# Two-slot staging buffer for the embedding rows between the ScalarE copy and the block-diagonal DMAs

A Trainium2 kernel in raw Bass, reviewed for correctness before it was run.

## The reference

~~~python
import numpy as np
import jax
import jax.numpy as jnp
def _softmax(x, axis=-1):
    return jax.nn.softmax(x, axis=axis)
def _gelu(x):
    return jax.nn.gelu(x, approximate=True)
def _silu(x):
    return jax.nn.silu(x)
def _sigmoid(x):
    return jax.nn.sigmoid(x)
def _layernorm(x, axis=-1, eps=1e-05):
    m = jnp.mean(x, axis=axis, keepdims=True)
    v = jnp.var(x, axis=axis, keepdims=True)
    return (x - m) / jnp.sqrt(v + eps)
def _scatter_add(tgt, idx, src, axis=0):
    return tgt.at[idx].add(src)
def _segment_sum(src, seg, n):
    return jax.ops.segment_sum(src, seg, n)
kernel_name = 'mk_dlrm_tower_d1_rec_r8_baf3f6'
def setup_inputs(seed: int=0):
    np.random.seed(seed)
    _w = jnp.asarray
    def _rec_inputs():
        import jax
        import jax.numpy as jnp
        _tk = jax.random.key(seed)
        dense_ctx = jax.random.normal(jax.random.fold_in(_tk, 190), (512, 16), jnp.float32)
        ids = jnp.stack([jax.random.randint(jax.random.fold_in(_tk, 200 + f), (512,), 0, v, jnp.int32) for f, v in enumerate([125000, 1250, 125000, 125000, 1000, 1000, 1000, 12500, 125000, 125000, 125000, 1000, 1250, 12500, 125000, 125000, 1000, 1250, 12500, 1250, 1250, 1250, 12500, 125000, 12500, 12500, 1000, 1250, 1000, 12500, 1000, 1000, 125000, 125000, 1000, 1250, 125000, 12500, 12500])], axis=1)
        tbl_0 = 0.05 * jax.random.normal(jax.random.fold_in(_tk, 500 + 0), (125000, 16), jnp.float32)
        tbl_1 = 0.05 * jax.random.normal(jax.random.fold_in(_tk, 500 + 1), (1250, 16), jnp.float32)
        tbl_2 = 0.05 * jax.random.normal(jax.random.fold_in(_tk, 500 + 2), (125000, 16), jnp.float32)
        tbl_3 = 0.05 * jax.random.normal(jax.random.fold_in(_tk, 500 + 3), (125000, 16), jnp.float32)
        tbl_4 = 0.05 * jax.random.normal(jax.random.fold_in(_tk, 500 + 4), (1000, 16), jnp.float32)
        tbl_5 = 0.05 * jax.random.normal(jax.random.fold_in(_tk, 500 + 5), (1000, 16), jnp.float32)
        tbl_6 = 0.05 * jax.random.normal(jax.random.fold_in(_tk, 500 + 6), (1000, 16), jnp.float32)
        tbl_7 = 0.05 * jax.random.normal(jax.random.fold_in(_tk, 500 + 7), (12500, 16), jnp.float32)
        tbl_8 = 0.05 * jax.random.normal(jax.random.fold_in(_tk, 500 + 8), (125000, 16), jnp.float32)
        tbl_9 = 0.05 * jax.random.normal(jax.random.fold_in(_tk, 500 + 9), (125000, 16), jnp.float32)
        tbl_10 = 0.05 * jax.random.normal(jax.random.fold_in(_tk, 500 + 10), (125000, 16), jnp.float32)
        tbl_11 = 0.05 * jax.random.normal(jax.random.fold_in(_tk, 500 + 11), (1000, 16), jnp.float32)
        tbl_12 = 0.05 * jax.random.normal(jax.random.fold_in(_tk, 500 + 12), (1250, 16), jnp.float32)
        tbl_13 = 0.05 * jax.random.normal(jax.random.fold_in(_tk, 500 + 13), (12500, 16), jnp.float32)
        tbl_14 = 0.05 * jax.random.normal(jax.random.fold_in(_tk, 500 + 14), (125000, 16), jnp.float32)
        tbl_15 = 0.05 * jax.random.normal(jax.random.fold_in(_tk, 500 + 15), (125000, 16), jnp.float32)
        tbl_16 = 0.05 * jax.random.normal(jax.random.fold_in(_tk, 500 + 16), (1000, 16), jnp.float32)
        tbl_17 = 0.05 * jax.random.normal(jax.random.fold_in(_tk, 500 + 17), (1250, 16), jnp.float32)
        tbl_18 = 0.05 * jax.random.normal(jax.random.fold_in(_tk, 500 + 18), (12500, 16), jnp.float32)
        tbl_19 = 0.05 * jax.random.normal(jax.random.fold_in(_tk, 500 + 19), (1250, 16), jnp.float32)
        tbl_20 = 0.05 * jax.random.normal(jax.random.fold_in(_tk, 500 + 20), (1250, 16), jnp.float32)
        tbl_21 = 0.05 * jax.random.normal(jax.random.fold_in(_tk, 500 + 21), (1250, 16), jnp.float32)
        tbl_22 = 0.05 * jax.random.normal(jax.random.fold_in(_tk, 500 + 22), (12500, 16), jnp.float32)
        tbl_23 = 0.05 * jax.random.normal(jax.random.fold_in(_tk, 500 + 23), (125000, 16), jnp.float32)
        tbl_24 = 0.05 * jax.random.normal(jax.random.fold_in(_tk, 500 + 24), (12500, 16), jnp.float32)
        tbl_25 = 0.05 * jax.random.normal(jax.random.fold_in(_tk, 500 + 25), (12500, 16), jnp.float32)
        tbl_26 = 0.05 * jax.random.normal(jax.random.fold_in(_tk, 500 + 26), (1000, 16), jnp.float32)
        tbl_27 = 0.05 * jax.random.normal(jax.random.fold_in(_tk, 500 + 27), (1250, 16), jnp.float32)
        tbl_28 = 0.05 * jax.random.normal(jax.random.fold_in(_tk, 500 + 28), (1000, 16), jnp.float32)
        tbl_29 = 0.05 * jax.random.normal(jax.random.fold_in(_tk, 500 + 29), (12500, 16), jnp.float32)
        tbl_30 = 0.05 * jax.random.normal(jax.random.fold_in(_tk, 500 + 30), (1000, 16), jnp.float32)
        tbl_31 = 0.05 * jax.random.normal(jax.random.fold_in(_tk, 500 + 31), (1000, 16), jnp.float32)
        tbl_32 = 0.05 * jax.random.normal(jax.random.fold_in(_tk, 500 + 32), (125000, 16), jnp.float32)
        tbl_33 = 0.05 * jax.random.normal(jax.random.fold_in(_tk, 500 + 33), (125000, 16), jnp.float32)
        tbl_34 = 0.05 * jax.random.normal(jax.random.fold_in(_tk, 500 + 34), (1000, 16), jnp.float32)
        tbl_35 = 0.05 * jax.random.normal(jax.random.fold_in(_tk, 500 + 35), (1250, 16), jnp.float32)
        tbl_36 = 0.05 * jax.random.normal(jax.random.fold_in(_tk, 500 + 36), (125000, 16), jnp.float32)
        tbl_37 = 0.05 * jax.random.normal(jax.random.fold_in(_tk, 500 + 37), (12500, 16), jnp.float32)
        tbl_38 = 0.05 * jax.random.normal(jax.random.fold_in(_tk, 500 + 38), (12500, 16), jnp.float32)
        _rk = jax.random.fold_in(_tk, 7)
        W_top1 = 0.0606339 * jax.random.normal(jax.random.fold_in(_tk, 801), (272, 512), jnp.float32)
        W_top2 = 0.0441942 * jax.random.normal(jax.random.fold_in(_tk, 802), (512, 256), jnp.float32)
        W_top3 = 0.0625 * jax.random.normal(jax.random.fold_in(_tk, 803), (256, 1), jnp.float32)
        b_top1 = jnp.zeros((512,), jnp.float32)
        b_top2 = jnp.zeros((256,), jnp.float32)
        return (dense_ctx, ids, tbl_0, tbl_1, tbl_2, tbl_3, tbl_4, tbl_5, tbl_6, tbl_7, tbl_8, tbl_9, tbl_10, tbl_11, tbl_12, tbl_13, tbl_14, tbl_15, tbl_16, tbl_17, tbl_18, tbl_19, tbl_20, tbl_21, tbl_22, tbl_23, tbl_24, tbl_25, tbl_26, tbl_27, tbl_28, tbl_29, tbl_30, tbl_31, tbl_32, tbl_33, tbl_34, tbl_35, tbl_36, tbl_37, tbl_38, W_top1, b_top1, W_top2, b_top2, W_top3)
    dense_ctx, ids, tbl_0, tbl_1, tbl_2, tbl_3, tbl_4, tbl_5, tbl_6, tbl_7, tbl_8, tbl_9, tbl_10, tbl_11, tbl_12, tbl_13, tbl_14, tbl_15, tbl_16, tbl_17, tbl_18, tbl_19, tbl_20, tbl_21, tbl_22, tbl_23, tbl_24, tbl_25, tbl_26, tbl_27, tbl_28, tbl_29, tbl_30, tbl_31, tbl_32, tbl_33, tbl_34, tbl_35, tbl_36, tbl_37, tbl_38, W_top1, b_top1, W_top2, b_top2, W_top3 = _rec_inputs()
    def _L0_rec_setup():
        import jax, jax.numpy as jnp
        import numpy as np
        NUM_FIELD = 39
        CIN_SIZE = [128, 128]
        EMBED_DIM = 16
        BATCH = 256
        key = jax.random.key(seed)
        k1, k2, k3 = jax.random.split(key, 3)
        x_emb = jax.random.normal(k1, (BATCH, NUM_FIELD, EMBED_DIM), dtype=jnp.float32)
        W0 = jax.random.normal(k2, (CIN_SIZE[0], NUM_FIELD * NUM_FIELD), dtype=jnp.float32) * 0.02
        W1 = jax.random.normal(k3, (CIN_SIZE[1], CIN_SIZE[0] * NUM_FIELD), dtype=jnp.float32) * 0.02
        return {'x_emb': x_emb, 'W0': W0, 'W1': W1}
    _L0_rec_all = _L0_rec_setup()
    _L0_rec_in = {k: v for k, v in _L0_rec_all.items() if k in ('W0', 'W1')}
    del _L0_rec_all
    return {'dense_ctx': dense_ctx, 'ids': ids, 'tbl_0': tbl_0, 'tbl_1': tbl_1, 'tbl_2': tbl_2, 'tbl_3': tbl_3, 'tbl_4': tbl_4, 'tbl_5': tbl_5, 'tbl_6': tbl_6, 'tbl_7': tbl_7, 'tbl_8': tbl_8, 'tbl_9': tbl_9, 'tbl_10': tbl_10, 'tbl_11': tbl_11, 'tbl_12': tbl_12, 'tbl_13': tbl_13, 'tbl_14': tbl_14, 'tbl_15': tbl_15, 'tbl_16': tbl_16, 'tbl_17': tbl_17, 'tbl_18': tbl_18, 'tbl_19': tbl_19, 'tbl_20': tbl_20, 'tbl_21': tbl_21, 'tbl_22': tbl_22, 'tbl_23': tbl_23, 'tbl_24': tbl_24, 'tbl_25': tbl_25, 'tbl_26': tbl_26, 'tbl_27': tbl_27, 'tbl_28': tbl_28, 'tbl_29': tbl_29, 'tbl_30': tbl_30, 'tbl_31': tbl_31, 'tbl_32': tbl_32, 'tbl_33': tbl_33, 'tbl_34': tbl_34, 'tbl_35': tbl_35, 'tbl_36': tbl_36, 'tbl_37': tbl_37, 'tbl_38': tbl_38, 'W_top1': W_top1, 'b_top1': b_top1, 'W_top2': W_top2, 'b_top2': b_top2, 'W_top3': W_top3, 'L0_rec_W0': _L0_rec_in['W0'], 'L0_rec_W1': _L0_rec_in['W1']}
def reference(dense_ctx, ids, tbl_0, tbl_1, tbl_2, tbl_3, tbl_4, tbl_5, tbl_6, tbl_7, tbl_8, tbl_9, tbl_10, tbl_11, tbl_12, tbl_13, tbl_14, tbl_15, tbl_16, tbl_17, tbl_18, tbl_19, tbl_20, tbl_21, tbl_22, tbl_23, tbl_24, tbl_25, tbl_26, tbl_27, tbl_28, tbl_29, tbl_30, tbl_31, tbl_32, tbl_33, tbl_34, tbl_35, tbl_36, tbl_37, tbl_38, W_top1, b_top1, W_top2, b_top2, W_top3, L0_rec_W0, L0_rec_W1):
    import jax
    import jax.numpy as jnp
    def _L0_rec_ref(x_emb, W0, W1):
        import jax, jax.numpy as jnp
        import numpy as np
        NUM_FIELD = 39
        CIN_SIZE = [128, 128]
        EMBED_DIM = 16
        BATCH = 256
        B, F, D = x_emb.shape
        x = x_emb
        outs = []
        for W in (W0, W1):
            last = x.shape[1]
            inter = (x[:, :, None, :] * x_emb[:, None, :, :]).reshape(B, last * F, D)
            x = jnp.einsum('bid,hi->bhd', inter, W)
            outs.append(x.sum(axis=-1))
        return jnp.concatenate(outs, axis=-1)
    e = jnp.stack([tbl_0[ids[:, 0]], tbl_1[ids[:, 1]], tbl_2[ids[:, 2]], tbl_3[ids[:, 3]], tbl_4[ids[:, 4]], tbl_5[ids[:, 5]], tbl_6[ids[:, 6]], tbl_7[ids[:, 7]], tbl_8[ids[:, 8]], tbl_9[ids[:, 9]], tbl_10[ids[:, 10]], tbl_11[ids[:, 11]], tbl_12[ids[:, 12]], tbl_13[ids[:, 13]], tbl_14[ids[:, 14]], tbl_15[ids[:, 15]], tbl_16[ids[:, 16]], tbl_17[ids[:, 17]], tbl_18[ids[:, 18]], tbl_19[ids[:, 19]], tbl_20[ids[:, 20]], tbl_21[ids[:, 21]], tbl_22[ids[:, 22]], tbl_23[ids[:, 23]], tbl_24[ids[:, 24]], tbl_25[ids[:, 25]], tbl_26[ids[:, 26]], tbl_27[ids[:, 27]], tbl_28[ids[:, 28]], tbl_29[ids[:, 29]], tbl_30[ids[:, 30]], tbl_31[ids[:, 31]], tbl_32[ids[:, 32]], tbl_33[ids[:, 33]], tbl_34[ids[:, 34]], tbl_35[ids[:, 35]], tbl_36[ids[:, 36]], tbl_37[ids[:, 37]], tbl_38[ids[:, 38]]], axis=1)
    z = _L0_rec_ref(e, L0_rec_W0, L0_rec_W1)
    z = z.reshape(z.shape[0], -1)
    h = jnp.concatenate([z, dense_ctx], axis=1)
    h = jnp.maximum(h @ W_top1 + b_top1, 0.0)
    h = jnp.maximum(h @ W_top2 + b_top2, 0.0)
    y = h @ W_top3
    return y
_drawn_inputs = setup_inputs
def setup_inputs(seed=0):
    import zlib
    import numpy as np
    out = dict(_drawn_inputs(seed))
    spreads = {'b_top1': (0.0, 0.1), 'b_top2': (0.0, 0.1)}
    factors = {'tbl_0': 8.0,
     'tbl_1': 8.0,
     'tbl_2': 8.0,
     'tbl_3': 8.0,
     'tbl_4': 8.0,
     'tbl_5': 8.0,
     'tbl_6': 8.0,
     'tbl_7': 8.0,
     'tbl_8': 8.0,
     'tbl_9': 8.0,
     'tbl_10': 8.0,
     'tbl_11': 8.0,
     'tbl_12': 8.0,
     'tbl_13': 8.0,
     'tbl_14': 8.0,
     'tbl_15': 8.0,
     'tbl_16': 8.0,
     'tbl_17': 8.0,
     'tbl_18': 8.0,
     'tbl_19': 8.0,
     'tbl_20': 8.0,
     'tbl_21': 8.0,
     'tbl_22': 8.0,
     'tbl_23': 8.0,
     'tbl_24': 8.0,
     'tbl_25': 8.0,
     'tbl_26': 8.0,
     'tbl_27': 8.0,
     'tbl_28': 8.0,
     'tbl_29': 8.0,
     'tbl_30': 8.0,
     'tbl_31': 8.0,
     'tbl_32': 8.0,
     'tbl_33': 8.0,
     'tbl_34': 8.0,
     'tbl_35': 8.0,
     'tbl_36': 8.0,
     'tbl_37': 8.0,
     'tbl_38': 8.0,
     'L0_rec_W1': 8.0}
    for name, (base, spread) in spreads.items():
        noise = np.random.default_rng([zlib.crc32(name.encode()), seed]).standard_normal(out[name].shape)
        drawn = base * np.exp(spread * noise) if base else spread * noise
        out[name] = jnp.asarray(drawn.astype(out[name].dtype))
    for name, factor in factors.items():
        out[name] = (out[name] * factor).astype(out[name].dtype)
    return out
~~~

## The kernel before

This version passed the check below.

~~~python
from contextlib import ExitStack
import numpy as np
import concourse.bass as bass
from concourse import mybir
F32 = mybir.dt.float32
F32R = mybir.dt.float32r
I32 = mybir.dt.int32
ALU = mybir.AluOpType
ACT = mybir.ActivationFunctionType
P = 128
B, F, D, H = 512, 39, 16, 128
M1, M2, DENSE = 512, 256, 16
TILES = B // P
CB = 512 // D
COLS = P // CB
NG, GB = 4, 8
GF = F + 1
CHUNKS = 6
LEFT = F * (F + 1) // 2 - CHUNKS * P
STEPS = 4
SLOTS = COLS * STEPS
SPLIT = 2 * F
PARTS = 3
PF = F // PARTS
LAST = STEPS - 1
LROWS = 96
def base_fields():
    extra = list(range(LEFT, LEFT + P - 3 * F))
    return [p % 32 for p in range(96)] + [32 + (p % 7) for p in range(21)] + extra
def pair_tables():
    base = base_fields()
    want = [CHUNKS * base.count(v) + (v < LEFT) for v in range(F)]
    out = [{v} | {(v + s) % F for s in range(1, F // 2 + 1)} for v in range(F)]
    while True:
        over = [v for v in range(F) if len(out[v]) > want[v]]
        if not over:
            break
        came, queue = {over[0]: None}, [over[0]]
        for v in queue:
            if len(out[v]) < want[v]:
                break
            for w in sorted(out[v]):
                if w not in came:
                    came[w] = v
                    queue.append(w)
        while came[v] is not None:
            out[came[v]].remove(v)
            out[v].add(came[v])
            v = came[v]
    left = {v: sorted(out[v] - {v})[0] for v in range(LEFT)}
    rest = {v: sorted(out[v] - ({left[v]} if v in left else set())) for v in range(F)}
    partner = [[rest[base[p]].pop(0) for p in range(P)] for _ in range(CHUNKS)]
    return partner, left
def t_uses(first):
    uses = [("emb", 0), ("base", 0)] if first else [("tr", -1), ("emb", 0), ("base", 0), ("xT", -2)]
    for c in range(COLS - 1):
        uses += [("base", c + 1)] + ([] if first and c == 0 else [("xT", c - 1)]) + [("tr", c)]
    return uses
T_FIRST, T_LATER, T_END = t_uses(True), t_uses(False), [("tr", -1), ("xT", -2), ("xT", -1)]
BEGIN = -5
Z_BEGIN = 5
def steps(tile):
    return range(BEGIN if tile is not None else 0, Z_BEGIN + 1 if isinstance(tile, int) else SLOTS + BEGIN)
def count(tile, per_tile, k):
    return k if tile is None else tile * per_tile + (per_tile + k)
def t_count(tile, use):
    if tile is None:
        return T_FIRST.index(use) + 1
    if use == ("tr", -2):
        return tile * len(T_LATER) + len(T_FIRST)
    uses = T_END if isinstance(tile, int) else T_LATER
    return tile * len(T_LATER) + (len(T_FIRST) + uses.index(use) + 1)
def build(nc, ids, dense_t, sel, ident, ones_col, w0a, w0b, w1, wt1, wt2, wt3, b1, b2, tables, out):
    ctx = ExitStack()
    with ctx:
        def sb(name, shape, dt=F32):
            return ctx.enter_context(nc.sbuf_tensor(name, shape, dt))
        def ps(name, shape):
            return ctx.enter_context(nc.psum_tensor(name, shape, F32))
        def sem(name):
            return ctx.enter_context(nc.semaphore(name))
        ids_sb = sb("ids_sb", [P, TILES * F], I32)
        idx = sb("idx", [P, F], I32)
        emb = sb("emb", [P, F * D])
        emb_split = sb("emb_split", [P, SPLIT, D])
        embT = sb("embT", [SPLIT, P, D], F32R)
        sel_r = sb("sel_r", [SPLIT, (CHUNKS + 2) * P], F32R)
        ident_sb = sb("ident_sb", [P, P])
        base_sb = sb("base_sb", [P, 2, 512])
        prod = sb("prod", [P, STEPS, 2, 512])
        prod_hi = sb("prod_hi", [P, STEPS, 2, 512], F32R)
        prod_lo = sb("prod_lo", [P, LAST, 2, 512], F32R)
        w0_hi = sb("w0_hi", [P, CHUNKS + 1, H], F32R)
        w0_lo = sb("w0_lo", [P, CHUNKS, H], F32R)
        w1_sb = sb("w1_sb", [P, F, H])
        x1_sb = sb("x1_sb", [P, 2, 512])
        x1T_hi = sb("x1T_hi", [P, COLS, NG, H], F32R)
        x1T_lo = sb("x1T_lo", [P, COLS, NG, H], F32R)
        e_rows = sb("e_rows", [P, NG, SPLIT])
        e_diag = [sb(f"e_diag{i}", [P, NG, 2, GB, GF], F32R) for i in range(COLS)]
        ones_sb = sb("ones_sb", [P, GB])
        gram_sb = sb("gram_sb", [P, GF, P])
        z1T = sb("z1T", [P, B])
        z2T = sb("z2T", [P, B])
        denseT = sb("denseT", [DENSE, B])
        wt1_sb = sb("wt1_sb", [P, 2, M1])
        wt1d_sb = sb("wt1d_sb", [DENSE, M1])
        wt2_sb = sb("wt2_sb", [P, M1 // P, M2])
        wt3_sb = sb("wt3_sb", [P, M2 // P])
        b1_sb = sb("b1_sb", [P, M1 // P])
        b2_sb = sb("b2_sb", [P, M2 // P])
        y_sb = sb("y_sb", [1, B])
        w0a_sb = prod[:, 0, :, :].rearrange("p a n -> p (a n)")[:, 0:(CHUNKS + 1) * H]
        w0b_sb = prod[:, 1, :, :].rearrange("p a n -> p (a n)")[:, 0:(CHUNKS + 1) * H]
        sel_sb = prod[0:SPLIT, 2, :, :].rearrange("p a n -> p (a n)")
        h1 = prod[:, 0:2, :, :].rearrange("p s a n -> p (s a) n")
        h2 = prod[:, 2, :, :]
        sel_ps = [ps(f"sel_ps{i}", [P, 2, 512]) for i in range(2)]
        x1_ps = ps("x1_ps", [P, 512])
        t_ps = ps("t_ps", [P, 512])
        gz_ps = [ps(f"gz_ps{i}", [P, 512]) for i in range(2)]
        z_ps = gz_ps[1]
        def emb_ps(q):
            return [gz_ps[0], gz_ps[1], t_ps, gz_ps[0]][q]
        ids_in = sem("ids_in")
        consts_in = sem("consts_in")
        w1_in = sem("w1_in")
        tower_in = sem("tower_in")
        idx_ready = sem("idx_ready")
        look_up_begun = sem("look_up_begun")
        looked_up = [sem(f"looked_up{p}") for p in range(PARTS)]
        sel_ready = sem("sel_ready")
        w0_sum = sem("w0_sum")
        w0_hi_done = sem("w0_hi_done")
        w0_ready = sem("w0_ready")
        diag_zero = sem("diag_zero")
        diag_ready = sem("diag_ready")
        emb_hi_done = sem("emb_hi_done")
        emb_lo_done = sem("emb_lo_done")
        emb_turned = sem("emb_turned")
        embT_done = sem("embT_done")
        t_full = sem("t_full")
        xT_hi_done = sem("xT_hi_done")
        t_free = sem("t_free")
        sel_done = sem("sel_done")
        mult_done = sem("mult_done")
        hi_done = sem("hi_done")
        lo_done = sem("lo_done")
        main_done = sem("main_done")
        x1_taken = sem("x1_taken")
        diag_in = [sem(f"diag_in{i}") for i in range(COLS)]
        g_done = sem("g_done")
        g_taken = sem("g_taken")
        z_done = sem("z_done")
        z_taken = sem("z_taken")
        h1_ps_done = sem("h1_ps_done")
        h1_done = sem("h1_done")
        h2_ps_done = sem("h2_ps_done")
        h2_done = sem("h2_done")
        y_ps_done = sem("y_ps_done")
        y_done = sem("y_done")
        y_out = sem("y_out")
        block = ctx.enter_context(nc.Block())
        @block.sync
        def _(sp):
            sp.dma_start(ids_sb[:, :].rearrange("p (t f) -> p t f", f=F),
                         ids.rearrange("(t p) f -> p t f", p=P)).then_inc(ids_in, 16)
            sp.dma_start(sel_sb, sel).then_inc(consts_in, 16)
            sp.dma_start(w0a_sb, w0a).then_inc(consts_in, 16)
            sp.dma_start(w0b_sb, w0b).then_inc(consts_in, 16)
            sp.dma_start(ident_sb[:, :], ident).then_inc(consts_in, 16)
            sp.dma_start(ones_sb[:, :], ones_col).then_inc(consts_in, 16)
            sp.dma_start(w1_sb[:, :, :], w1).then_inc(w1_in, 16)
            sp.dma_start(denseT[:, :], dense_t).then_inc(tower_in, 16)
            sp.dma_start(wt1_sb[:, :, :], wt1[0:2 * P, :].rearrange("(k p) n -> p k n", p=P)).then_inc(tower_in, 16)
            sp.dma_start(wt1d_sb[:, :], wt1[2 * P:2 * P + DENSE, :]).then_inc(tower_in, 16)
            sp.dma_start(wt2_sb[:, :, :], wt2.rearrange("(k p) n -> p k n", p=P)).then_inc(tower_in, 16)
            sp.dma_start(wt3_sb[:, :], wt3).then_inc(tower_in, 16)
            sp.dma_start(b1_sb[:, :], b1).then_inc(tower_in, 16)
            sp.dma_start(b2_sb[:, :], b2).then_inc(tower_in, 16)
            sp.wait_ge(diag_ready, COLS)
            def diagonals(tile):
                for c in range(0 if tile is None else -1, 0 if isinstance(tile, int) else COLS - 1):
                    sp.wait_ge(t_free, t_count(tile, ("tr", c)))
                    for g in range(GB):
                        rows = slice(g * D, (g + 1) * D)
                        sp.dma_start(e_diag[c % COLS][rows, :, :, g, 0:F].bitcast(F32),
                                     e_rows[rows, :, :].rearrange("p n (s f) -> p n s f", s=2),
                                     ).then_inc(diag_in[c % COLS], 16)
            diagonals(None)
            with sp.Fori(0, TILES - 1) as u:
                diagonals(u)
            diagonals(TILES - 1)
            sp.wait_ge(y_done, 1)
            sp.dma_start(out, y_sb[:, :]).then_inc(y_out, 16)
            sp.wait_ge(y_out, 16)
        @block.gpsimd
        def _(pool):
            pool.wait_ge(ids_in, 16)
            def look_up(tile):
                first = 0 if tile is None else (tile + 1) * F
                for p in range(PARTS):
                    if tile is not None:
                        pool.wait_ge(emb_lo_done, tile * PARTS + (p + 1))
                    nc.gpsimd.tensor_copy(idx[:, p * PF:(p + 1) * PF],
                                          ids_sb[:, bass.ds(first + p * PF, PF)]).then_inc(idx_ready, 1)
                    pool.wait_ge(idx_ready, count(tile, PARTS, p + 1))
                    pool.sem_inc(look_up_begun, 1)
                    for f in range(p * PF, (p + 1) * PF):
                        pool.indirect_dma_start(
                            emb[:, f * D:(f + 1) * D], None, tables[f],
                            bass.IndirectOffsetOnAxis(ap=idx[:, f:f + 1], axis=0),
                        ).then_inc(looked_up[p], 16)
            look_up(None)
            with pool.Fori(0, TILES - 1) as u:
                look_up(u)
        @block.tensor
        def _(pe):
            def selector(c):
                return sel_r[:, c * P:(c + 1) * P]
            def samples(b0, n):
                return embT[:, b0:b0 + n, :].rearrange("p b d -> p (b d)")
            def column(c):
                return samples(c % COLS * CB, CB)
            def t_turn(tile, use):
                if tile is not None or use != T_FIRST[0]:
                    pe.wait_ge(t_free, t_count(tile, use) - 1)
            def transpose_emb(tile, q):
                if q == 0:
                    pe.wait_ge(emb_lo_done, count(tile, PARTS, PARTS))
                if q == 1 and tile is not None:
                    pe.wait_ge(z_taken, 2 * tile + 1)
                if q == 2:
                    t_turn(tile, ("emb", 0))
                if q == 3:
                    pe.wait_ge(embT_done, count(tile, 3, 1))
                for k in range(4):
                    mm = nc.tensor.transpose(emb_ps(q)[0:SPLIT, k * P:(k + 1) * P],
                                             emb_split[:, :, 4 * q + k], ident_sb[:, :])
                mm.then_inc(t_full if q == 2 else emb_turned, 1)
            def base_rows(tile, c):
                t_turn(tile, ("base", c))
                if tile is None and c == 0:
                    pe.wait_ge(embT_done, 3)
                nc.tensor.matmul(t_ps[:, :], selector(0), column(c), start=True, stop=True).then_inc(t_full, 1)
            def emb_rows(tile, c):
                t_turn(tile, ("tr", c))
                for g in range(NG):
                    b0 = (c % COLS) * CB + g * GB
                    mm = nc.tensor.transpose(
                        t_ps[:, g * SPLIT:(g + 1) * SPLIT],
                        samples(b0, GB).bitcast(F32),
                        ident_sb[0:SPLIT, 0:SPLIT])
                mm.then_inc(t_full, 1)
            def transpose_x1(tile, c):
                t_turn(tile, ("xT", c))
                pe.wait_ge(x1_taken, count(tile, COLS, c + 1))
                for g in range(NG):
                    mm = nc.tensor.transpose(t_ps[:, g * P:(g + 1) * P], x1_sb[:, c % 2, g * P:(g + 1) * P],
                                             ident_sb[:, :])
                mm.then_inc(t_full, 1)
            def partners(tile, n):
                c, s = divmod(n, STEPS)
                if tile is not None or n >= 2:
                    pe.wait_ge(mult_done, count(tile, SLOTS, n - 1))
                if n == 0:
                    pe.wait_ge(t_free, t_count(tile, ("emb", 0)))
                    pe.wait_ge(embT_done, count(tile, 3, 3))
                    if tile is None:
                        pe.wait_ge(sel_ready, 1)
                if s < LAST:
                    for a in range(2):
                        mm = nc.tensor.matmul(sel_ps[s % 2][:, a, :], selector(1 + 2 * s + a), column(c),
                                              start=True, stop=True)
                else:
                    mm = nc.tensor.matmul(sel_ps[s % 2][0:LROWS, 0, :], selector(1 + CHUNKS)[:, 0:LROWS],
                                          column(c), start=True, stop=True)
                mm.then_inc(sel_done, 1)
            def main(tile, n):
                c, s = divmod(n, STEPS)
                if tile is None and n == 0:
                    pe.wait_ge(w0_ready, 1)
                if s == 0 and (tile is not None or c > 0):
                    pe.wait_ge(x1_taken, count(tile, COLS, c))
                pe.wait_ge(lo_done, count(tile, SLOTS, n + 1))
                if s < LAST:
                    for a in range(2):
                        k = 2 * s + a
                        hi, lo = prod_hi[:, s, a, :], prod_lo[:, s, a, :]
                        nc.tensor.matmul(x1_ps[:, :], w0_hi[:, k, :], hi, start=(k == 0), stop=False)
                        nc.tensor.matmul(x1_ps[:, :], w0_hi[:, k, :], lo, start=False, stop=False)
                        mm = nc.tensor.matmul(x1_ps[:, :], w0_lo[:, k, :], hi, start=False, stop=False)
                else:
                    mm = nc.tensor.matmul(x1_ps[:, :], w0_hi[0:LROWS, CHUNKS, :], prod_hi[0:LROWS, s, 0, :],
                                          start=False, stop=True)
                mm.then_inc(main_done, 1)
            def gram(tile, c, g):
                if g == 0:
                    if c >= -2:
                        pe.wait_ge(t_free, t_count(tile, ("xT", c)))
                    pe.wait_ge(diag_in[c % COLS], count(tile, 16 * GB, 0))
                if c > -COLS or g > 1:
                    pe.wait_ge(g_taken, count(tile, SLOTS, NG * c + g - 1))
                o = gz_ps[g % 2][:, 0:GB * GF]
                e_hi = e_diag[c % COLS][:, g, 0, :, :].rearrange("p b f -> p (b f)")
                e_lo = e_diag[c % COLS][:, g, 1, :, :].rearrange("p b f -> p (b f)")
                nc.tensor.matmul(o, x1T_hi[:, c % COLS, g, :], e_hi, start=True, stop=False)
                nc.tensor.matmul(o, x1T_hi[:, c % COLS, g, :], e_lo, start=False, stop=False)
                nc.tensor.matmul(o, x1T_lo[:, c % COLS, g, :], e_hi, start=False, stop=True).then_inc(g_done, 1)
            def layer2(tile, j0, j1):
                if j0 == 0:
                    pe.wait_ge(g_taken, count(tile, SLOTS, 0))
                for j in range(j0, j1):
                    mm = nc.tensor.matmul(z_ps[:, 0:P], w1_sb[:, j, :], gram_sb[:, j, :],
                                          start=(j == 0), stop=(j == F - 1))
                if j1 == F:
                    mm.then_inc(z_done, 1)
            def do_tile(tile):
                first, last = tile is None, isinstance(tile, int)
                if first:
                    for q in range(4):
                        transpose_emb(tile, q)
                    base_rows(tile, 0)
                    for n in range(3):
                        partners(tile, n)
                for n in steps(tile):
                    c, s = divmod(n, STEPS)
                    if n < 0 or not last:
                        main(tile, n)
                    if n + 3 < 0 or not last:
                        partners(tile, n + 3)
                    if n == -4:
                        emb_rows(tile, -1)
                        if not last:
                            for q in range(4):
                                transpose_emb(tile, q)
                    if n == -3 and not last:
                        base_rows(tile, 0)
                    if s == 0 and n >= 0 and not last:
                        base_rows(tile, c + 1)
                    if -3 <= n < Z_BEGIN and not first:
                        for i in range(2 * n + 6, 2 * n + 8):
                            gram(tile, i // NG - COLS, i % NG)
                    if n >= Z_BEGIN and not first and not last:
                        j = n - Z_BEGIN
                        layer2(tile, j * F // 6, (j + 1) * F // 6)
                    if n == -2:
                        transpose_x1(tile, -2)
                    if s == 0 and n >= 0 and not (first and c == 0) and not (last and c > 0):
                        transpose_x1(tile, c - 1)
                    if s == 2 and n >= 0 and not last:
                        emb_rows(tile, c)
            pe.wait_ge(consts_in, 80)
            do_tile(None)
            pe.wait_ge(w1_in, 16)
            with pe.Fori(0, TILES - 1) as u:
                do_tile(u)
            end = TILES - 1
            do_tile(end)
            layer2(end, 0, F)
            pe.wait_ge(tower_in, 7 * 16)
            pe.wait_ge(z_taken, 2 * TILES + 1)
            for m in range(M1 // P):
                o = sel_ps[m // 2][:, m % 2, :]
                cols = slice(m * P, (m + 1) * P)
                nc.tensor.matmul(o, wt1_sb[:, 0, cols], z1T[:, :], start=True, stop=False)
                nc.tensor.matmul(o, wt1_sb[:, 1, cols], z2T[:, :], start=False, stop=False)
                nc.tensor.matmul(o, wt1d_sb[:, cols], denseT[:, :], start=False, stop=True).then_inc(h1_ps_done, 1)
            for m in range(M2 // P):
                o = [x1_ps, gz_ps[0]][m]
                for k in range(M1 // P):
                    pe.wait_ge(h1_done, k + 1)
                    mm = nc.tensor.matmul(o[:, :], wt2_sb[:, k, m * P:(m + 1) * P], h1[:, k, :],
                                          start=(k == 0), stop=(k == M1 // P - 1))
                mm.then_inc(h2_ps_done, 1)
            for k in range(M2 // P):
                pe.wait_ge(h2_done, k + 1)
                mm = nc.tensor.matmul(t_ps[0:1, :], wt3_sb[:, k:k + 1], h2[:, k, :],
                                      start=(k == 0), stop=(k == M2 // P - 1))
            mm.then_inc(y_ps_done, 1)
        @block.scalar
        def _(act):
            def copy(o, i):
                return nc.scalar.activation(o, i, ACT.Copy)
            def split_emb(tile):
                for p in range(PARTS):
                    act.wait_ge(looked_up[p], count(tile, 16 * PF, 16 * PF))
                    fields = slice(p * PF, (p + 1) * PF)
                    copy(emb_split[:, fields, :].bitcast(F32R),
                         emb[:, p * PF * D:(p + 1) * PF * D].rearrange("p (f d) -> p f d", d=D),
                         ).then_inc(emb_hi_done, 1)
            def take_embT(tile, q):
                if q == 2:
                    act.wait_ge(t_full, t_count(tile, ("emb", 0)))
                else:
                    act.wait_ge(emb_turned, count(tile, 3, min(q + 1, 3)))
                done = copy(embT[:, :, 4 * q:4 * q + 4].rearrange("p b d -> p d b"),
                            emb_ps(q)[0:SPLIT, :].rearrange("p (d b) -> p d b", d=4))
                done.then_inc(t_free if q == 2 else embT_done, 1)
            def take_base(tile, c):
                act.wait_ge(t_full, t_count(tile, ("base", c)))
                if tile is not None or c >= 2:
                    act.wait_ge(mult_done, count(tile, SLOTS, STEPS * (c - 1)))
                copy(base_sb[:, c % 2, :], t_ps[:, :]).then_inc(t_free, 1)
            def take_emb_rows(tile, c):
                act.wait_ge(t_full, t_count(tile, ("tr", c)))
                if tile is not None or c > 0:
                    act.wait_ge(diag_in[(c - 1) % COLS], count(tile, 16 * GB, 0 if c <= 0 else 16 * GB))
                copy(e_rows[:, :, :].rearrange("p n f -> p (n f)"), t_ps[:, 0:NG * SPLIT]).then_inc(t_free, 1)
            def take_x1T(tile, c):
                act.wait_ge(t_full, t_count(tile, ("xT", c)))
                copy(x1T_hi[:, c % COLS, :, :].rearrange("p n h -> p (n h)"), t_ps[:, :]).then_inc(xT_hi_done, 1)
            def products_hi(tile, n):
                s = n % STEPS
                act.wait_ge(mult_done, count(tile, SLOTS, n + 1))
                if tile is not None or n >= STEPS:
                    act.wait_ge(main_done, count(tile, SLOTS, n - STEPS + 1))
                if s < LAST:
                    copy(prod_hi[:, s, :, :], prod[:, s, :, :]).then_inc(hi_done, 1)
                else:
                    copy(prod_hi[0:LROWS, s, 0, :], prod[0:LROWS, s, 0, :]).then_inc(hi_done, 1)
            def take_x1(tile, c):
                act.wait_ge(main_done, count(tile, SLOTS, STEPS * (c + 1)))
                copy(x1_sb[:, c % 2, :], x1_ps[:, :]).then_inc(x1_taken, 1)
            def take_gram(tile, c, g):
                act.wait_ge(g_done, count(tile, SLOTS, NG * c + g + 1))
                if c == -COLS and g == 0:
                    act.wait_ge(z_taken, 2 * tile + 1)
                b0 = (c % COLS) * CB + g * GB
                copy(gram_sb[:, :, b0:b0 + GB].rearrange("p j b -> p b j"),
                     gz_ps[g % 2][:, 0:GB * GF].rearrange("p (b j) -> p b j", b=GB)).then_inc(g_taken, 1)
            def do_tile(tile):
                first, last = tile is None, isinstance(tile, int)
                if first:
                    split_emb(tile)
                    for q in range(4):
                        take_embT(tile, q)
                    take_base(tile, 0)
                    products_hi(tile, 0)
                for n in steps(tile):
                    c, s = divmod(n, STEPS)
                    if n + 1 < 0 or not last:
                        products_hi(tile, n + 1)
                    if n == BEGIN and not last:
                        split_emb(tile)
                    if -2 <= n <= Z_BEGIN and not first:
                        for i in range(2 * n + 4, 2 * n + 6):
                            take_gram(tile, i // NG - COLS, i % NG)
                    if n == -4:
                        take_emb_rows(tile, -1)
                        if not last:
                            for q in range(4):
                                take_embT(tile, q)
                    if n == -1:
                        take_x1T(tile, -2)
                    if n == -3 and not last:
                        take_base(tile, 0)
                    if s == 0 and n >= 0 and not last:
                        take_base(tile, c + 1)
                    if s == 1 and n > 0 and not (first and c == 0) and not (last and c > 0):
                        take_x1T(tile, c - 1)
                    if s == 3 and n != -1 and not (last and n > 0):
                        take_emb_rows(tile, c)
                    if s == 3 and (n < 0 or not last):
                        take_x1(tile, c)
            act.wait_ge(w0_sum, 1)
            copy(w0_hi[:, :, :].rearrange("p k h -> p (k h)"), w0a_sb).then_inc(w0_hi_done, 1)
            do_tile(None)
            with act.Fori(0, TILES - 1) as u:
                do_tile(u)
            end = TILES - 1
            do_tile(end)
            act.wait_ge(tower_in, 7 * 16)
            for m in range(M1 // P):
                act.wait_ge(h1_ps_done, m + 1)
                nc.scalar.activation(h1[:, m, :], sel_ps[m // 2][:, m % 2, :], ACT.Relu,
                                     bias=b1_sb[:, m:m + 1]).then_inc(h1_done, 1)
            for m in range(M2 // P):
                act.wait_ge(h2_ps_done, m + 1)
                nc.scalar.activation(h2[:, m, :], [x1_ps, gz_ps[0]][m][:, :], ACT.Relu,
                                     bias=b2_sb[:, m:m + 1]).then_inc(h2_done, 1)
            act.wait_ge(y_ps_done, 1)
            copy(y_sb[:, :], t_ps[0:1, :]).then_inc(y_done, 1)
        @block.vector
        def _(dve):
            def subtract(o, whole, hi):
                return nc.vector.tensor_tensor(o, whole, hi, ALU.subtract)
            def split_emb(tile):
                for p in range(PARTS):
                    dve.wait_ge(emb_hi_done, count(tile, PARTS, p + 1))
                    subtract(emb_split[:, F + p * PF:F + (p + 1) * PF, :],
                             emb[:, p * PF * D:(p + 1) * PF * D].rearrange("p (f d) -> p f d", d=D),
                             emb_split[:, p * PF:(p + 1) * PF, :]).then_inc(emb_lo_done, 1)
            def multiply(tile, n):
                c, s = divmod(n, STEPS)
                dve.wait_ge(sel_done, count(tile, SLOTS, n + 1))
                if s == 0:
                    dve.wait_ge(t_free, t_count(tile, ("base", c)))
                if tile is not None or n >= STEPS:
                    dve.wait_ge(hi_done, count(tile, SLOTS, n - STEPS + 1))
                if s < LAST:
                    base = base_sb[:, c % 2, :].unsqueeze(1).to_broadcast([P, 2, 512])
                    nc.vector.tensor_tensor(prod[:, s, :, :], sel_ps[s % 2][:, :, :], base,
                                            ALU.mult).then_inc(mult_done, 1)
                else:
                    nc.vector.tensor_tensor(prod[0:LROWS, s, 0, :], sel_ps[s % 2][0:LROWS, 0, :],
                                            base_sb[0:LROWS, c % 2, :], ALU.mult).then_inc(mult_done, 1)
            def products_lo(tile, n):
                s = n % STEPS
                dve.wait_ge(hi_done, count(tile, SLOTS, n + 1))
                if tile is not None or n >= STEPS:
                    dve.wait_ge(main_done, count(tile, SLOTS, n - STEPS + 1))
                if s < LAST:
                    subtract(prod_lo[:, s, :, :], prod[:, s, :, :],
                             prod_hi[:, s, :, :].bitcast(F32)).then_inc(lo_done, 1)
                else:
                    subtract(prod_hi[32:64, s, 0, :], prod[32:64, s, 0, :],
                             prod_hi[32:64, s, 0, :].bitcast(F32)).then_inc(lo_done, 1)
            def take_x1T(tile, c):
                dve.wait_ge(xT_hi_done, count(tile, COLS, c + 1))
                subtract(x1T_lo[:, c % COLS, :, :].rearrange("p n h -> p (n h)"), t_ps[:, :],
                         x1T_hi[:, c % COLS, :, :].rearrange("p n h -> p (n h)").bitcast(F32)).then_inc(t_free, 1)
            def take_z(tile):
                dve.wait_ge(g_taken, count(tile, SLOTS, 0))
                nc.vector.tensor_copy(z1T[:, bass.ds(tile * P, P)], gram_sb[:, F, :]).then_inc(z_taken, 1)
                dve.wait_ge(z_done, tile + 1)
                nc.vector.tensor_copy(z2T[:, bass.ds(tile * P, P)], z_ps[:, 0:P]).then_inc(z_taken, 1)
            def do_tile(tile):
                first, last = tile is None, isinstance(tile, int)
                if first:
                    split_emb(tile)
                    multiply(tile, 0)
                    multiply(tile, 1)
                    products_lo(tile, 0)
                for n in steps(tile):
                    c, s = divmod(n, STEPS)
                    if n + 2 < 0 or not last:
                        multiply(tile, n + 2)
                    if n + 1 < 0 or not last:
                        products_lo(tile, n + 1)
                    if n == BEGIN and not last:
                        split_emb(tile)
                    if n == -1:
                        take_x1T(tile, -2)
                    if s == 1 and n > 0 and not (first and c == 0) and not (last and c > 0):
                        take_x1T(tile, c - 1)
                    if n == SLOTS + BEGIN - 1 and not first:
                        take_z(tile)
            for i in range(COLS):
                nc.vector.memset(e_diag[i][:, :, :, :, :].bitcast(F32), 0.0).then_inc(diag_zero, 1)
            dve.wait_ge(consts_in, 80)
            nc.vector.tensor_copy(sel_r[:, :], sel_sb).then_inc(sel_ready, 1)
            nc.vector.tensor_tensor(w0a_sb, w0a_sb, w0b_sb, ALU.add).then_inc(w0_sum, 1)
            dve.wait_ge(diag_zero, COLS)
            for i in range(COLS):
                for g in range(NG):
                    last = nc.vector.tensor_copy(e_diag[i][:, g, 0, :, F], ones_sb[:, :])
                last.then_inc(diag_ready, 1)
            dve.wait_ge(w0_hi_done, 1)
            n = CHUNKS * H
            subtract(w0_lo[:, :, :].rearrange("p k h -> p (k h)"), w0a_sb[:, 0:n],
                     w0_hi[:, 0:CHUNKS, :].rearrange("p k h -> p (k h)").bitcast(F32)).then_inc(z_taken, 1)
            subtract(w0_hi[64:96, CHUNKS, :], w0a_sb[64:96, n:n + H],
                     w0_hi[64:96, CHUNKS, :].bitcast(F32)).then_inc(w0_ready, 1)
            do_tile(None)
            with dve.Fori(0, TILES - 1) as u:
                do_tile(u)
            end = TILES - 1
            do_tile(end)
            take_z(end)
def kernel(**inputs):
    import concourse.bacc as bacc
    from concourse.bass_utils import run_bass_kernel_spmd
    partner, left = pair_tables()
    base = base_fields()
    sel = np.zeros((SPLIT, CHUNKS + 2, P), np.float32)
    rows = np.arange(P)
    left_rows = [(r + v, v, w) for r in (0, 32, 64) for v, w in left.items()]
    for s in range(2):
        sel[s * F + np.array(base), 0, rows] = 1
        for c in range(CHUNKS):
            sel[s * F + np.array(partner[c]), 1 + c, rows] = 1
        for p, _, w in left_rows:
            sel[s * F + w, 1 + CHUNKS, p] = 1
    w0 = np.asarray(inputs["L0_rec_W0"])
    w0a = np.zeros((P, CHUNKS + 1, H), w0.dtype)
    w0b = np.zeros((P, CHUNKS + 1, H), w0.dtype)
    for p, c, i, j in ([(p, c, base[p], partner[c][p]) for c in range(CHUNKS) for p in range(P)]
                       + [(p, CHUNKS, i, j) for p, i, j in left_rows]):
        w0a[p, c] = w0[:, i * F + j]
        if i != j:
            w0b[p, c] = w0[:, j * F + i]
    w1 = np.asarray(inputs["L0_rec_W1"]).reshape(H, H, F).transpose(1, 2, 0)
    arrays = {
        "ids": np.asarray(inputs["ids"]),
        "dense_t": np.asarray(inputs["dense_ctx"]).T,
        "sel": sel.reshape(SPLIT, -1),
        "ident": np.eye(P, dtype=np.float32),
        "ones_col": (np.arange(P)[:, None] // D == np.arange(GB)[None, :]).astype(np.float32),
        "w0a": w0a.reshape(P, -1),
        "w0b": w0b.reshape(P, -1),
        "w1": w1,
        "wt1": np.asarray(inputs["W_top1"]),
        "wt2": np.asarray(inputs["W_top2"]),
        "wt3": np.asarray(inputs["W_top3"]).reshape(M2 // P, P).T,
        "b1": np.asarray(inputs["b_top1"]).reshape(M1 // P, P).T,
        "b2": np.asarray(inputs["b_top2"]).reshape(M2 // P, P).T,
    }
    for f in range(F):
        arrays[f"tbl_{f}"] = np.asarray(inputs[f"tbl_{f}"])
    arrays = {n: np.ascontiguousarray(a) for n, a in arrays.items()}
    nc = bacc.Bacc("TRN2", target_bir_lowering=False, num_devices=1)
    aps = {n: nc.dram_tensor(f"{n}_dram", a.shape, mybir.dt.from_np(a.dtype), kind="ExternalInput").ap()
           for n, a in arrays.items()}
    out = nc.dram_tensor("y_dram", (1, B), F32, kind="ExternalOutput").ap()
    tables = [aps.pop(f"tbl_{f}") for f in range(F)]
    build(nc, tables=tables, out=out, **aps)
    r = run_bass_kernel_spmd(nc, [{f"{n}_dram": a for n, a in arrays.items()}], core_ids=[0])
    return r.results[0]["y_dram"].reshape(B, 1)
~~~

## The change

The change lets ScalarE copy the next column's transposed embedding rows out of PSUM while the DMAs that spread the previous column into `e_diag` are still running. `e_rows` gains a leading dimension of two, chosen by `c % 2` on both the ScalarE side and the SP side. ScalarE now waits for the DMAs of the column two back, the last readers of the slot it is about to overwrite, instead of the column one back.

~~~diff
--- before.py
+++ after.py
@@ -95,9 +95,9 @@
         w1_sb = sb("w1_sb", [P, F, H])
         x1_sb = sb("x1_sb", [P, 2, 512])
         x1T_hi = sb("x1T_hi", [P, COLS, NG, H], F32R)
         x1T_lo = sb("x1T_lo", [P, COLS, NG, H], F32R)
-        e_rows = sb("e_rows", [P, NG, SPLIT])
+        e_rows = sb("e_rows", [P, 2, NG, SPLIT])
         e_diag = [sb(f"e_diag{i}", [P, NG, 2, GB, GF], F32R) for i in range(COLS)]
         ones_sb = sb("ones_sb", [P, GB])
         gram_sb = sb("gram_sb", [P, GF, P])
         z1T = sb("z1T", [P, B])
@@ -184,9 +184,9 @@
                     sp.wait_ge(t_free, t_count(tile, ("tr", c)))
                     for g in range(GB):
                         rows = slice(g * D, (g + 1) * D)
                         sp.dma_start(e_diag[c % COLS][rows, :, :, g, 0:F].bitcast(F32),
-                                     e_rows[rows, :, :].rearrange("p n (s f) -> p n s f", s=2),
+                                     e_rows[rows, c % 2, :, :].rearrange("p n (s f) -> p n s f", s=2),
                                      ).then_inc(diag_in[c % COLS], 16)
             diagonals(None)
             with sp.Fori(0, TILES - 1) as u:
                 diagonals(u)
@@ -403,11 +403,11 @@
                     act.wait_ge(mult_done, count(tile, SLOTS, STEPS * (c - 1)))
                 copy(base_sb[:, c % 2, :], t_ps[:, :]).then_inc(t_free, 1)
             def take_emb_rows(tile, c):
                 act.wait_ge(t_full, t_count(tile, ("tr", c)))
-                if tile is not None or c > 0:
-                    act.wait_ge(diag_in[(c - 1) % COLS], count(tile, 16 * GB, 0 if c <= 0 else 16 * GB))
-                copy(e_rows[:, :, :].rearrange("p n f -> p (n f)"), t_ps[:, 0:NG * SPLIT]).then_inc(t_free, 1)
+                if tile is not None or c > 1:
+                    act.wait_ge(diag_in[(c - 2) % COLS], count(tile, 16 * GB, 0 if c <= 1 else 16 * GB))
+                copy(e_rows[:, c % 2, :, :].rearrange("p n f -> p (n f)"), t_ps[:, 0:NG * SPLIT]).then_inc(t_free, 1)
             def take_x1T(tile, c):
                 act.wait_ge(t_full, t_count(tile, ("xT", c)))
                 copy(x1T_hi[:, c % COLS, :, :].rearrange("p n h -> p (n h)"), t_ps[:, :]).then_inc(xT_hi_done, 1)
             def products_hi(tile, n):
~~~

## The check

The check is the build for the chip, then a run in the instruction-level simulator with its race detector on. The run must end, and the outputs must be finite and agree with the reference within bounds. The ways it can end:

A. it passes
B. a data race: two accesses to the same memory (SBUF, PSUM or DRAM) that nothing orders, a PSUM bank conflict among them
C. a semaphore race: a wait that different increments can meet, or an increment or clear that is not ordered with a wait and can change what the wait sees
D. deadlock or hang: instructions wait on each other for ever, whether the build finds the cycle, the simulator stops, or the run times out
E. NaN or inf turns up in an output or on the way
F. wrong values: finite, but they differ from the reference by more than the check allows
G. a read of memory that was never written or still holds another tile's data, or an access out of bounds
H. the build refuses the kernel: no space, an operand or instruction that the hardware rules do not allow, or a check of the builder such as low-precision accumulation
I. the chip stops the program with an error

## The review, before the run

The edit touches one buffer, `e_rows`, and the ScalarE wait that guards it. The wait in `take_emb_rows` deserves the least trust, because it counts backwards across tile boundaries.

**Which columns run where.** ScalarE calls `take_emb_rows` at `n=3` (c=0) and `n=7` (c=1) in the first pass. Each loop trip calls it at `n=-5` (c=-2), `n=-4` (c=-1), `n=3` and `n=7`. The last pass calls it only for c=-2 and c=-1. SP issues c=0,1,2 in `diagonals(None)`, then -1,0,1,2 per trip, then -1. Column 2 is therefore c=2 on SP and c=-2 on ScalarE. Both give slot 0. Column 3 is c=-1 on both sides, which gives slot 1. `COLS` is 4, so parity carries over from tile to tile.

**Overwrite against DMA read, with numbers** (`count(u,128,0)` is 128(u+1)):
- First pass, c=0 and c=1: each slot's first use, so no wait is needed. The condition `c > 1` skips both.
- c=-2: waits `diag_in[0]` ≥ 128(u+1), which is column 0 of the same tile, the previous reader of slot 0.
- c=-1: waits `diag_in[1]` ≥ 128(u+1), column 1, the previous reader of slot 1.
- c=0: waits `diag_in[2]` ≥ 128(u+1), column 2 of the previous tile. SP issued it in the previous pass.
- c=1: waits `diag_in[3]` ≥ 128(u+1), column 3, which SP issued at c=-1 of this trip.
- Last pass: `diag_in[0]` and `diag_in[1]` ≥ 512, four waves of 8 DMAs × 16. All four have been issued.

The branch that returns `16 * GB` for c>1 is never reached.

**Write against read.** SP still waits `t_free` ≥ `t_count(tile, ("tr", c))`, and that increment is on the ScalarE copy itself. `t_count(tile, ("tr", -2))` is 13·tile+10, the same value SP computes for c=2 in the preceding pass. PE's `t_turn` keeps the `t_free` increments in one total order, so SP running late does no harm.

**Semaphore ambiguity.** The Trainium skill's DMA page warns that DMAs sharing a semaphore can satisfy a partial count early. Each wait here is for a whole wave. The next wave on the same `diag_in` is four columns later, and ScalarE has observed the earlier wave at two columns later. SP reaches the next wave only through a later ScalarE `t_free` increment. No two waves of one semaphore are in flight together.

**Ordering lost with the old wait.** `diag_in[c-1]` told ScalarE about SP and its DMAs. Reuse of `e_diag` does not depend on it. For example, `take_gram` for column 0 waits `g_done` by `n=-1`, before the `n=3` copy whose `t_free` lets SP rewrite `e_diag[0]`. Columns 1, 2 and 3 are consumed by `n=1`, `n=3` and `n=5`, before their next writes. PE waits on `diag_in` itself in `gram`, and the ones column reaches it through SP's `wait_ge(diag_ready, COLS)`.

**Deadlock.** Every new wait is for an earlier DMA wave than the old one, already released by an earlier ScalarE copy. No cycle appears.

**PSUM.** `t_ps` still changes hands through `t_full` and `t_free`. `gz_ps` reuse is guarded by `embT_done`, `g_taken` and `z_taken`, or transitively by `lo_done`. None of these is touched.

**Shapes.** `e_rows[rows, c % 2, :, :]` is [16,4,78], viewed as [16,4,2,39], which matches the destination. ScalarE writes all 128×312 words of a slot before any DMA reads it. The two slots are disjoint byte ranges in each partition.

**Space.** The SBUF tensors sum to about 199,756 bytes per partition, 1,248 more than before. The Trainium skill's SBUF page gives about 208 KiB (212,992 bytes) usable.

**Numerics.** The same values are copied through the same operations.

Chances: A 94%, B 2%, C 1%, D 1%, E 0.3%, F 0.7%, G 0.3%, H 0.6%, I 0.1%.

Forecast: A

## The result

The version passed the check.

## Which parts matter

Each of these was run through the same check:

- the change without its part at lines 99 to 99 (from `e_rows = sb("e_rows", [P, NG, SPLIT])`) of the kernel before: was refused by the build ("IndexError: too many indices for AP: access pattern is 3-dimensional, but 4 were indexed /   line 617, in kernel: build(nc, tables=tables, out=out, **aps) /   line 164, in build: @block.sync")
- the change without its part at lines 188 to 188 (from `e_rows[rows, :, :].rearrange("p n (s f) -> p n s f", s=2),`) of the kernel before: was refused by the build ("ValueError: Input dims and shape must have the same length. input_dims = [["p"], ["n"], ["s", "f"]], input_shape = [16, 2, 4, 78] /   line 617, in kernel: build(nc, tables=tables, out=out, **aps) /   line 164, in build: @block.sync")
- the change without its part at lines 407 to 409 (from `if tile is not None or c > 0:`) of the kernel before: was refused by the build ("ValueError: Input dims and shape must have the same length. input_dims = [["p"], ["n"], ["f"]], input_shape = [128, 2, 4, 78] /   line 381, in build: @block.scalar /   line 468, in _: do_tile(None)")

## Why

The change holds because the ScalarE write, the SP reads and the wait between them all move to a two-slot cycle with the same column parity.

**Slot agreement.** ScalarE writes `e_rows[:, c % 2, :, :]` and SP reads `e_rows[rows, c % 2, :, :]`. The third column of a pass is c=2 on SP but c=-2 on ScalarE, one pass later. The fourth is c=-1 on both. Both names of the third column give slot 0, and c=-1 gives slot 1. This works because `COLS` is 4; an odd `COLS` would give one column different slots on the two engines.

**Write before read.** SP waits `sp.wait_ge(t_free, t_count(tile, ("tr", c)))`, and the ScalarE copy carries that increment. For the third column of the first pass SP waits for `len(T_FIRST)` = 10. ScalarE's call with c=-2 in the first loop trip waits for `t_full` 0·13+10 = 10. These are the same use of `t_ps`.

**Read before overwrite.** A wave is 8 DMAs of 16, so 128. In trip u the four waits are for 128(u+1):
- c=-2 waits on `diag_in[0]`, and c=-1 on `diag_in[1]`. Both waves were issued in the pass before.
- c=0 waits on `diag_in[2]`, also issued in the pass before.
- c=1 waits on `diag_in[3]`, issued at c=-1 of this trip.

In the last pass c=-2 and c=-1 wait for 512, and four waves exist for each. The two first-pass calls write fresh slots, and `c > 1` skips their wait.

**The small slip nearest by.** The edit also moves the threshold to `0 if c <= 1 else 16 * GB`. With the old `c <= 0`, c=1 in trip 0 would wait for `diag_in[3]` ≥ 256. SP issues that second wave only at c=-1 of trip 1. That waits for a ScalarE copy that stands after the waiting one in ScalarE's code, so the run would hang (not run). Dropping the wait altogether would let ScalarE overwrite, at c=-2 and c=-1, a slot that DMAs may still read (not run); at c=0 and c=1 the `g_done` waits in `take_gram` already follow PE's wait on the same `diag_in` wave. Keeping the old `(c - 1) % COLS` wait with its old counts would be safe but would give up the overlap (not run).

**What the looser wait released.** `e_diag` reuse never hung on it. PE's `gram` reads `e_diag[0]`, and ScalarE sees those reads done through the `g_done` waits of `take_gram` at n=-2 and n=-1, before the n=3 copy that lets SP rewrite it. Columns 1, 2 and 3 are seen consumed by n=1, n=3 and n=5, ahead of the copies at n=7 and, in the next pass, n=-5 and n=-4. Each wave of a `diag_in` semaphore that has a successor is seen in full by ScalarE two columns later, before the copy that releases the next wave. Two waves therefore never mix on one semaphore.

**What the runs decide.** The full change passed the check with the race detector on. All three runs with a part left out were refused by the build over dimension counts. They show that the allocation, the SP view and the ScalarE copy must change together. They do not test the wait, because the third part joins the wait and the copy, and its refusal is a shape error. That the new wait is sufficient rests on the counts above and on the one passing run; no run shows that it is necessary. No timing is shown, so any speed gained is unsettled.

## On a chip

The simulator pass leaves open whether the extra slot saves time on a chip, since no run above measures that. For ordering, the Trainium skill's page "DMA: Bandwidth & Descriptors" says only the full semaphore increment means all data has landed; by the code, every `diag_in` wait here is for complete waves, and no later wave can fill the count early.

## The review in hindsight

The forecast was right. The deciding step was the table under "Overwrite against DMA read, with numbers", which gave each of the four columns its semaphore and value and found the wave that supplies it, across the loop boundary and into the last pass. The paragraph on "Ordering lost with the old wait" closed the other real risk, that the looser wait had been protecting `e_diag`.

One gap: the review noted that the branch returning `16 * GB` is never reached, but did not say that the move from `c <= 0` to `c <= 1` is what makes it so. With the old threshold, c=1 would wait for a wave released only by a later ScalarE copy. That number was the easiest to get wrong in the edit.

## What to carry to other kernels

When a single buffer becomes two slots, recompute three things together: the slot index on every engine, which earlier reader the wait names, and the count it expects on each side of a trip boundary. Check that slot parity survives the wrap, above all where engines give one column different numbers. Then ask what else the older, tighter wait was ordering, and find the line that still orders it. A build refusal over shapes, as in the three runs here, says nothing about whether the new wait is right.
